# Group-norm statistics shared between the Vector and Scalar engines, with a reordered weight prologue, smaller on-chip buffers and a changed mask-move order

A Trainium2 kernel in raw Bass, reviewed for correctness before it was run.

## The reference

~~~python
import numpy as np
import jax
import jax.numpy as jnp
def _softmax(x, axis=-1):
    return jax.nn.softmax(x, axis=axis)
def _gelu(x):
    return jax.nn.gelu(x, approximate=True)
def _silu(x):
    return jax.nn.silu(x)
def _sigmoid(x):
    return jax.nn.sigmoid(x)
def _layernorm(x, axis=-1, eps=1e-5):
    m = jnp.mean(x, axis=axis, keepdims=True)
    v = jnp.var(x, axis=axis, keepdims=True)
    return (x - m) / jnp.sqrt(v + eps)
def _scatter_add(tgt, idx, src, axis=0):
    return tgt.at[idx].add(src)
def _segment_sum(src, seg, n):
    return jax.ops.segment_sum(src, seg, n)
kernel_name = 'mk_conv_preact_d1_conv_nchw128_7919fc'
def setup_inputs(seed: int = 0):
    np.random.seed(seed)
    _w = jnp.asarray
    def _rec_inputs():
        import jax
        import jax.numpy as jnp
        _gk = jax.random.key(seed)
        x = -0.0002091 + 1 * jax.random.normal(jax.random.fold_in(_gk, 1), (16, 128, 112, 112), jnp.float32)
        return x
    x = _rec_inputs()
    def _L0_conv_setup():
        import jax, jax.numpy as jnp
        import numpy as np
        BLOCK = 4
        KEEP = 2
        def nm_sparsify_last(t, m=BLOCK, n=KEEP):
            shape = t.shape
            b = t.reshape(-1, m)
            a = jnp.abs(b)
            topv, _ = jax.lax.top_k(a, n)
            thr = topv[:, n - 1:n]
            keep = (a >= thr) & (a != 0.0)
            return jnp.where(keep, b, 0.0).reshape(shape)
        def sparsify_input(x):
            xc = jnp.transpose(x, (0, 2, 3, 1))
            xc = nm_sparsify_last(xc)
            return jnp.transpose(xc, (0, 3, 1, 2))
        def sparsify_weight(w):
            wc = jnp.transpose(w, (0, 2, 3, 1))
            wc = nm_sparsify_last(wc)
            return jnp.transpose(wc, (0, 3, 1, 2))
        key = jax.random.key(seed)
        k1, k2, k3 = jax.random.split(key, 3)
        x = jax.random.normal(k1, (16, 128, 112, 112), dtype=jnp.float32)
        weight = jax.random.normal(k2, (128, 128, 3, 3), dtype=jnp.float32) * 0.05
        bias_p = jax.random.normal(k3, (128,), dtype=jnp.float32)
        return {'x': x, 'weight': weight, 'bias_p': bias_p}
    _L0_conv_all = _L0_conv_setup()
    _L0_conv_in = {k: v for k, v in _L0_conv_all.items() if k in ('weight', 'bias_p', )}
    del _L0_conv_all
    return {
        "x": x,
        "L0_conv_weight": _L0_conv_in["weight"],
        "L0_conv_bias_p": _L0_conv_in["bias_p"],
    }
def reference(x, L0_conv_weight, L0_conv_bias_p):
    import jax
    import jax.numpy as jnp
    def _L0_conv_ref(x, weight, bias_p):
        import jax, jax.numpy as jnp
        import numpy as np
        BLOCK = 4
        KEEP = 2
        def nm_sparsify_last(t, m=BLOCK, n=KEEP):
            shape = t.shape
            b = t.reshape(-1, m)
            a = jnp.abs(b)
            topv, _ = jax.lax.top_k(a, n)
            thr = topv[:, n - 1:n]
            keep = (a >= thr) & (a != 0.0)
            return jnp.where(keep, b, 0.0).reshape(shape)
        def sparsify_input(x):
            xc = jnp.transpose(x, (0, 2, 3, 1))
            xc = nm_sparsify_last(xc)
            return jnp.transpose(xc, (0, 3, 1, 2))
        def sparsify_weight(w):
            wc = jnp.transpose(w, (0, 2, 3, 1))
            wc = nm_sparsify_last(wc)
            return jnp.transpose(wc, (0, 3, 1, 2))
        xs = sparsify_input(x)
        ws = sparsify_weight(weight)
        out = jax.lax.conv_general_dilated(xs, ws, window_strides=(1, 1), padding=((1, 1), (1, 1)), lhs_dilation=(1, 1), rhs_dilation=(1, 1), dimension_numbers=('NCHW', 'OIHW', 'NCHW'), feature_group_count=1)
        return out + bias_p[None, :, None, None]
    def _gn(v, G=32, eps=1e-5):
        B_, C_, H_, W_ = v.shape
        g = v.reshape(B_, G, C_ // G, H_, W_)
        m = jnp.mean(g, axis=(2, 3, 4), keepdims=True)
        s = jnp.var(g, axis=(2, 3, 4), keepdims=True)
        return ((g - m) / jnp.sqrt(s + eps)).reshape(v.shape)
    def _ln_c(v, eps=1e-6):
        m = jnp.mean(v, axis=1, keepdims=True)
        s = jnp.var(v, axis=1, keepdims=True)
        return (v - m) / jnp.sqrt(s + eps)
    def _ln_t(v, eps=1e-5):
        m = jnp.mean(v, axis=-1, keepdims=True)
        s = jnp.var(v, axis=-1, keepdims=True)
        return (v - m) / jnp.sqrt(s + eps)
    def _to_tokens(v):
        B_, C_, H_, W_ = v.shape
        return v.reshape(B_, C_, H_ * W_).transpose(0, 2, 1)
    def _from_tokens(t, like):
        B_, C_, H_, W_ = like.shape
        return t.transpose(0, 2, 1).reshape(B_, C_, H_, W_)
    x = x + _L0_conv_ref(_gn(x), L0_conv_weight, L0_conv_bias_p)
    return x
_drawn_inputs = setup_inputs
def setup_inputs(seed=0):
    import zlib
    import numpy as np
    out = dict(_drawn_inputs(seed))
    spreads = {}
    factors = {}
    for name, (base, spread) in spreads.items():
        noise = np.random.default_rng([zlib.crc32(name.encode()), seed]).standard_normal(out[name].shape)
        drawn = base * np.exp(spread * noise) if base else spread * noise
        out[name] = jnp.asarray(drawn.astype(out[name].dtype))
    for name, factor in factors.items():
        out[name] = (out[name] * factor).astype(out[name].dtype)
    return out
~~~

## The kernel before

This version passed the check below.

~~~python
from contextlib import ExitStack
import numpy as np
import concourse.bass as bass
from concourse import mybir
ALU = mybir.AluOpType
ACT = mybir.ActivationFunctionType
F32 = mybir.dt.float32
F16 = mybir.dt.float16
U32 = mybir.dt.uint32
U8 = mybir.dt.uint8
P = 128
IMAGES, H, W = 16, 112, 112
PIX = H * W
BLOCK = 4
GROUPS = P // BLOCK
TAPS = 9
EPS = 1e-5
CHUNKS = 7
CROWS = H // CHUNKS
CPIX = CROWS * W
QUARTERS = P // GROUPS
QPIX = CPIX // QUARTERS
PAIRS = CROWS // 2
QUADS = 2
QROWS = CROWS // QUADS
QP = QROWS // 2
TPIX = QP * W
BN = 448
BNS = CPIX // BN
XSCALE = 128.0
WSCALE = 4096.0
TINY = 2.0 ** -100
MSCALE = 2.0 ** -13
def conv_kernel(nc, x, weight, bias, ident, inject, avg_chan, avg_block, out):
    x_chan = x.rearrange("b c h w -> b c (h w)")
    out_chan = out.rearrange("b c h w -> b c (h w)")
    x_block = x.rearrange("b (g j) h w -> b g j (h w)", j=BLOCK)
    w_rows = weight.rearrange("o c kh kw -> o (c kh kw)")
    bias_col = bias.rearrange("(p a) -> p a", a=1)
    with ExitStack() as ctx:
        def sb(name, shape, dt):
            return ctx.enter_context(nc.sbuf_tensor(name, shape, dt))
        def sem(name):
            return ctx.enter_context(nc.semaphore(name))
        xs = sb("xs", [P, 2, PIX], F32)
        x16 = sb("x16", [P, 2, H + 2, W], F16)
        v16 = sb("v16", [P, 2, 4, 2, PAIRS, W], F16)
        m16 = sb("m16", [P, 2, 2, TPIX], F16)
        xb = sb("xb", [P, BLOCK, QPIX], F32)
        tmp = sb("tmp", [P, BLOCK, QPIX], F32)
        mask_b = sb("mask_b", [P, BLOCK, QPIX], U8)
        mask_c = sb("mask_c", [P, CPIX], U8)
        z = sb("z", [P, CPIX], F32)
        stage = sb("stage", [P, CROWS, W], F32)
        w_hi = sb("w_hi", [P, TAPS, P], F16)
        w_lo = sb("w_lo", [P, TAPS, P], F16)
        w_sum = sb("w_sum", [P, 2, 2, 3, P], F16)
        ident_s = sb("ident_s", [P, P], F16)
        inject_s = sb("inject_s", [P, 2, P], F16)
        avg_c = sb("avg_c", [P, P], F32)
        avg_b = sb("avg_b", [P, P], F32)
        bias_s = sb("bias_s", [P, 1], F32)
        w_pow = sb("w_pow", [P, 4], F32)
        bstat = sb("bstat", [P, CHUNKS * BNS, 6], F32)
        cstat = sb("cstat", [P, 2], F32)
        small = sb("small", [P, 6], F32)
        params = sb("params", [P, 2, 3], F32)
        banks = ctx.enter_context(nc.psum_tensor("banks", [P, 2, 4, 512], F32))
        w_trans = banks[:, :, :, :].rearrange("p a b n -> p (a b) n").bitcast(F16)
        mean_c_ps = banks[:, 0, 3, TPIX:TPIX + 1]
        mean_b_ps = banks[:, 0, 3, TPIX + 1:TPIX + 2]
        var_ps = banks[:, 1, 3, TPIX:TPIX + 1]
        at = [0]
        def weight_space(n, dt=F32):
            words = n if dt == F32 else n // 2
            at[0] += words
            view = xs[:, 1, at[0] - words:at[0]]
            return view if dt == F32 else view.bitcast(dt)
        WN = P * TAPS
        wraw, wabs, wmask, wsp, wlo32 = (weight_space(WN) for _ in range(5))
        wmin, wmax = weight_space(WN // 2), weight_space(WN // 2)
        whr, wlr = weight_space(WN, F16), weight_space(WN, F16)
        outer = weight_space(WN // 3)
        wsum = [[weight_space(WN // 3, F16) for _ in range(2)] for _ in range(2)]
        turned = [(whr.rearrange("o (c t) -> o c t", t=TAPS)[:, :, n], w_hi[:, n, :]) for n in range(TAPS)]
        turned += [(wlr.rearrange("o (c t) -> o c t", t=TAPS)[:, :, n], w_lo[:, n, :]) for n in (0, 1, 2, 6, 7, 8)]
        turned += [(wsum[n][m].rearrange("o (c k) -> o c k", k=3)[:, :, k], w_sum[:, n, m, k, :])
                   for n in range(2) for m in range(2) for k in range(3)]
        WEIGHTS = len(turned)
        consts_in = sem("consts_in")
        x_loaded = [[sem(f"x_loaded{p}{k}") for k in range(CHUNKS)] for p in range(2)]
        stored = [[sem(f"stored{p}{k}") for k in range(CHUNKS)] for p in range(2)]
        xb_loaded = sem("xb_loaded")
        zeroed = sem("zeroed")
        w_step = sem("w_step")
        w_abs_done = sem("w_abs_done")
        w_ready = sem("w_ready")
        w_turned = sem("w_turned")
        w_kept = sem("w_kept")
        bn_done = sem("bn_done")
        chan_stats = sem("chan_stats")
        group_mean = sem("group_mean")
        mean_kept = sem("mean_kept")
        negmean_kept = sem("negmean_kept")
        mean_off = sem("mean_off")
        chan_var = sem("chan_var")
        group_var = sem("group_var")
        var_eps = sem("var_eps")
        root = sem("root")
        inv_root = sem("inv_root")
        root_twice = sem("root_twice")
        inv_twice = sem("inv_twice")
        scale_kept = sem("scale_kept")
        abs_done = sem("abs_done")
        pair_min = sem("pair_min")
        pair_max = sem("pair_max")
        max_of_min = sem("max_of_min")
        min_of_max = sem("min_of_max")
        thr_done = sem("thr_done")
        mask_done = sem("mask_done")
        mask_out_done = sem("mask_out_done")
        mask_moved = sem("mask_moved")
        z_done = sem("z_done")
        hi_done = sem("hi_done")
        lo_done = sem("lo_done")
        v_done = sem("v_done")
        m_done = sem("m_done")
        m_kept = sem("m_kept")
        quad_done = sem("quad_done")
        set_free = sem("set_free")
        stage_free = sem("stage_free")
        mask_dram = nc.dram_tensor("mask_dram", (QUARTERS, P * QPIX), U8).ap()
        mask_out = mask_dram.rearrange("q (g n) -> (q g) n", g=GROUPS)
        mask_in = mask_dram.rearrange("q (p n) -> p q n", n=QPIX)
        block = ctx.enter_context(nc.Block())
        def slots(eng, slot):
            def image(i, p):
                b = 2 * i + p
                for s in range(CHUNKS):
                    slot(i, b, p, s, CHUNKS * b + s)
            with eng.Fori(0, IMAGES // 2 - 1) as i:
                image(i, 0)
                image(i, 1)
            image(IMAGES // 2 - 1, 0)
            image(IMAGES // 2 - 1, 1)
        def exists(c):
            return not isinstance(c, int) or c < IMAGES * CHUNKS
        def ahead(i, p, s, n):
            m = CHUNKS * p + s + n
            return i + m // (2 * CHUNKS), m // CHUNKS % 2, m % CHUNKS
        def pix(k):
            return slice(k * CPIX, (k + 1) * CPIX)
        def rows(part, k):
            return x16[:, part, 1 + k * CROWS:1 + (k + 1) * CROWS, :].rearrange("p h w -> p (h w)")
        @block.sync
        def _(sp):
            def load_block(b, k):
                for q in range(QUARTERS):
                    px = slice(k * CPIX + q * QPIX, k * CPIX + (q + 1) * QPIX)
                    sp.dma_start(xb[GROUPS * q:GROUPS * (q + 1), :, :],
                                 x_block[b, :, :, px]).then_inc(xb_loaded, 16)
            def move_mask(c, following):
                sp.wait_ge(mask_done, c + 1)
                sp.dma_start(mask_out, mask_b[:, :, :].rearrange("p j n -> p (j n)")).then_inc(mask_out_done, 16)
                if following is not None:
                    load_block(*following)
                sp.wait_ge(mask_out_done, 16 * (c + 1))
                sp.dma_start(mask_c[:, :].rearrange("p (q n) -> p q n", q=QUARTERS), mask_in).then_inc(mask_moved, 16)
            sp.dma_start(wraw, w_rows).then_inc(consts_in, 16)
            sp.dma_start(bias_s[:, :], bias_col).then_inc(consts_in, 16)
            sp.dma_start(ident_s[:, :], ident).then_inc(consts_in, 16)
            sp.dma_start(inject_s[:, :, :], inject).then_inc(consts_in, 16)
            sp.dma_start(avg_c[:, :], avg_chan).then_inc(consts_in, 16)
            sp.dma_start(avg_b[:, :], avg_block).then_inc(consts_in, 16)
            load_block(0, 0)
            for c in range(4):
                move_mask(c, (0, c + 1))
            def slot(i, b, p, s, t):
                if exists(t + 4):
                    fi, fp, fk = ahead(i, p, s, 5)
                    move_mask(t + 4, (2 * fi + fp, fk) if exists(t + 5) else None)
            slots(sp, slot)
        @block.gpsimd
        def _(pool):
            for k in range(CHUNKS):
                pool.dma_start(xs[:, 0, pix(k)], x_chan[0, :, pix(k)]).then_inc(x_loaded[0][k], 16)
            nc.gpsimd.memset(x16[:, :, 0, :], 0.0).then_inc(zeroed, 1)
            nc.gpsimd.memset(x16[:, :, H + 1, :], 0.0).then_inc(zeroed, 1)
            pool.wait_ge(w_turned, WEIGHTS)
            for k in range(CHUNKS):
                pool.dma_start(xs[:, 1, pix(k)], x_chan[1, :, pix(k)]).then_inc(x_loaded[1][k], 16)
            def slot(i, b, p, s, t):
                pool.wait_ge(stage_free, t + 2)
                pool.dma_start(out_chan[b, :, pix(s)], xs[:, p, pix(s)]).then_inc(stored[p][s], 16)
                if exists(t + 2 * CHUNKS):
                    pool.wait_ge(stored[p][s], 16 * (i + 1))
                    pool.dma_start(xs[:, p, pix(s)], x_chan[b + 2, :, pix(s)]).then_inc(x_loaded[p][s], 16)
            slots(pool, slot)
            for p in range(2):
                for k in range(CHUNKS):
                    pool.wait_ge(stored[p][k], 16 * (IMAGES // 2))
        @block.scalar
        def _(act):
            def absolute(c, i, p, k):
                act.wait_ge(xb_loaded, 64 * (c + 1))
                if k == 0:
                    act.wait_ge(negmean_kept, 2 * i + p + 1)
                nc.scalar.activation(xb[:, :, :], xb[:, :, :], ACT.Abs, bias=params[:, p, 1:2],
                                     scale=1.0).then_inc(abs_done, 1)
            def high(c, i, p, k):
                act.wait_ge(z_done, c + 1)
                if k == 0:
                    act.wait_ge(scale_kept, 2 * i + p + 1)
                nc.scalar.activation(rows(0, k), z[:, :], ACT.Copy, scale=params[:, p, 2:3]).then_inc(hi_done, 1)
            def square_root(n):
                act.wait_ge(var_eps, n + 1)
                nc.scalar.activation(small[:, 3:4], small[:, 2:3], ACT.Sqrt).then_inc(root, 1)
            def keep_m(t, q):
                act.wait_ge(m_done, QUADS * t + q + 1)
                nc.scalar.activation(m16[:, q, :, :], banks[:, q, 2:4, 0:TPIX], ACT.Copy,
                                     scale=MSCALE).then_inc(m_kept, 1)
            def evacuate(t, q):
                act.wait_ge(quad_done, QUADS * t + q + 1)
                if q == 0:
                    act.wait_ge(stage_free, t + 1)
                dst = stage[:, q * QROWS:(q + 1) * QROWS, :].rearrange("p (r e) w -> p e r w", e=2)
                src = banks[:, q, 0:2, 0:TPIX].rearrange("p e (r w) -> p e r w", w=W)
                nc.scalar.activation(dst, src, ACT.Identity, bias=bias_s[:, 0:1],
                                     scale=w_pow[:, 3:4]).then_inc(set_free, 1)
            act.sem_inc(set_free, 2)
            act.wait_ge(consts_in, 96)
            nc.scalar.activation(wabs, wraw, ACT.Abs).then_inc(w_abs_done, 1)
            square_root(0)
            for c in range(3):
                absolute(c, 0, 0, c)
                high(c, 0, 0, c)
            absolute(3, 0, 0, 3)
            absolute(4, 0, 0, 4)
            def slot(i, b, p, s, t):
                if s == 3 and exists(t + CHUNKS):
                    square_root(b + 1)
                keep_m(t, 0)
                evacuate(t, 0)
                keep_m(t, 1)
                if exists(t + 3):
                    high(t + 3, *ahead(i, p, s, 3))
                evacuate(t, 1)
                if exists(t + 5):
                    absolute(t + 5, *ahead(i, p, s, 5))
            slots(act, slot)
        @block.vector
        def _(dve):
            V = nc.vector
            def stats(i, p, k):
                dve.wait_ge(x_loaded[p][k], 16 * (i + 1))
                for m in range(BNS):
                    px = k * CPIX + m * BN
                    ins = V.bn_stats(out=bstat[:, k * BNS + m, :], in_=xs[:, p, px:px + BN])
                ins.then_inc(bn_done, 1)
            def channel_stats():
                V.bn_aggr(out=cstat[:, :], in_=bstat[:, :, :].rearrange("p a b -> p (a b)")).then_inc(chan_stats, 1)
            def keep_means(n, p):
                dve.wait_ge(group_mean, n + 1)
                V.tensor_copy(params[:, p, 0:1], mean_c_ps).then_inc(mean_kept, 1)
                V.tensor_scalar(params[:, p, 1:2], mean_b_ps, -1.0, None, ALU.mult).then_inc(negmean_kept, 1)
                dve.wait_ge(mean_kept, n + 1)
                V.tensor_tensor(small[:, 0:1], cstat[:, 0:1], params[:, p, 0:1], ALU.subtract).then_inc(mean_off, 1)
                dve.wait_ge(mean_off, n + 1)
                V.scalar_tensor_tensor(out=small[:, 1:2], in0=small[:, 0:1], scalar=small[:, 0:1],
                                       in1=cstat[:, 1:2], op0=ALU.mult, op1=ALU.add).then_inc(chan_var, 1)
            def keep_var(n):
                dve.wait_ge(group_var, n + 1)
                V.tensor_scalar(small[:, 2:3], var_ps, EPS, None, ALU.add).then_inc(var_eps, 1)
            def keep_scale(n, p):
                dve.wait_ge(root, n + 1)
                V.reciprocal(small[:, 4:5], small[:, 3:4]).then_inc(inv_root, 1)
                dve.wait_ge(inv_root, n + 1)
                V.scalar_tensor_tensor(out=small[:, 5:6], in0=small[:, 2:3], scalar=small[:, 4:5],
                                       in1=small[:, 3:4], op0=ALU.mult, op1=ALU.add).then_inc(root_twice, 1)
                dve.wait_ge(root_twice, n + 1)
                V.reciprocal(small[:, 4:5], small[:, 5:6]).then_inc(inv_twice, 1)
                dve.wait_ge(inv_twice, n + 1)
                V.tensor_scalar(params[:, p, 2:3], small[:, 4:5], 2.0 * XSCALE, None, ALU.mult).then_inc(scale_kept, 1)
            def find_mask(c):
                dve.wait_ge(abs_done, c + 1)
                V.tensor_tensor(tmp[:, 0:2, :], xb[:, 0:2, :], xb[:, 2:4, :], ALU.min).then_inc(pair_min, 1)
                V.tensor_tensor(tmp[:, 2:4, :], xb[:, 0:2, :], xb[:, 2:4, :], ALU.max).then_inc(pair_max, 1)
                dve.wait_ge(pair_min, c + 1)
                V.tensor_tensor(tmp[:, 0, :], tmp[:, 0, :], tmp[:, 1, :], ALU.max).then_inc(max_of_min, 1)
                dve.wait_ge(pair_max, c + 1)
                V.tensor_tensor(tmp[:, 2, :], tmp[:, 2, :], tmp[:, 3, :], ALU.min).then_inc(min_of_max, 1)
                dve.wait_ge(max_of_min, c + 1)
                dve.wait_ge(min_of_max, c + 1)
                V.tensor_tensor(tmp[:, 1, :], tmp[:, 0, :], tmp[:, 2, :], ALU.max).then_inc(thr_done, 1)
                dve.wait_ge(thr_done, c + 1)
                V.tensor_tensor(mask_b[:, :, :], xb[:, :, :], tmp[:, 1:2, :].to_broadcast([P, BLOCK, QPIX]),
                                ALU.is_ge).then_inc(mask_done, 1)
            def sparse(c, i, p, k):
                dve.wait_ge(mask_moved, 16 * (c + 1))
                V.scalar_tensor_tensor(out=z[:, :], in0=xs[:, p, pix(k)], scalar=params[:, p, 0:1],
                                       in1=mask_c[:, :], op0=ALU.subtract, op1=ALU.mult).then_inc(z_done, 1)
            def low(c, i, p, k):
                dve.wait_ge(hi_done, c + 1)
                V.scalar_tensor_tensor(out=rows(1, k), in0=z[:, :], scalar=params[:, p, 2:3], in1=rows(0, k),
                                       op0=ALU.mult, op1=ALU.subtract).then_inc(lo_done, 1)
            def combine(c, i, p, k, lows):
                dve.wait_ge(lo_done, lows)
                ring = (p * CHUNKS + k) % 2
                d0, d1, d2, d3 = (x16[:, :, k * CROWS + n:k * CROWS + n + CROWS - 1:2, :] for n in range(4))
                V.tensor_tensor(v16[:, ring, 0], d0, d2, ALU.subtract)
                V.tensor_tensor(v16[:, ring, 1], d1, d2, ALU.add)
                V.tensor_tensor(v16[:, ring, 2], d2, d1, ALU.subtract)
                V.tensor_tensor(v16[:, ring, 3], d3, d1, ALU.subtract).then_inc(v_done, 1)
            def residual(t, k, p):
                dve.wait_ge(set_free, QUADS * (t + 1) + 2)
                V.tensor_tensor(xs[:, p, pix(k)], xs[:, p, pix(k)], stage[:, :, :].rearrange("p h w -> p (h w)"),
                                ALU.add).then_inc(stage_free, 1)
            dve.sem_inc(stage_free, 1)
            steps = [0]
            def step(ins, wait=True):
                steps[0] += 1
                ins.then_inc(w_step, 1)
                if wait:
                    dve.wait_ge(w_step, steps[0])
            def by_four(v):
                return v.rearrange("o (g j t) -> o g j t", j=BLOCK, t=TAPS)
            def by_two(v):
                return v.rearrange("o (g j t) -> o g j t", j=2, t=TAPS)
            def tap_row(v, n):
                return v.rearrange("o (c r k) -> o c r k", r=3, k=3)[:, :, n, :]
            dve.wait_ge(w_abs_done, 1)
            step(V.tensor_tensor(by_two(wmin), by_four(wabs)[:, :, 0:2, :], by_four(wabs)[:, :, 2:4, :], ALU.min))
            step(V.tensor_tensor(by_two(wmax), by_four(wabs)[:, :, 0:2, :], by_four(wabs)[:, :, 2:4, :], ALU.max))
            w_thr, w_min = by_two(wmin)[:, :, 0, :], by_two(wmax)[:, :, 0, :]
            step(V.tensor_tensor(w_thr, w_thr, by_two(wmin)[:, :, 1, :], ALU.max))
            step(V.tensor_tensor(w_min, w_min, by_two(wmax)[:, :, 1, :], ALU.min))
            step(V.tensor_tensor(w_thr, w_thr, w_min, ALU.max))
            for j in range(BLOCK):
                step(V.tensor_tensor(by_four(wmask)[:, :, j, :], by_four(wabs)[:, :, j, :], w_thr, ALU.is_ge),
                     wait=False)
            step(V.tensor_reduce(w_pow[:, 0:1], wabs, mybir.AxisListType.X, ALU.max))
            step(V.tensor_tensor(wsp, wraw, wmask, ALU.mult))
            step(V.tensor_scalar(w_pow[:, 0:1], w_pow[:, 0:1], TINY, None, ALU.max))
            step(V.tensor_scalar(w_pow[:, 1:2].bitcast(U32), w_pow[:, 0:1].bitcast(U32), 0x7F800000, None,
                                 ALU.bitwise_and))
            step(V.reciprocal(w_pow[:, 2:3], w_pow[:, 1:2]))
            step(V.tensor_scalar(w_pow[:, 3:4], w_pow[:, 1:2], 1.0 / (XSCALE * WSCALE), None, ALU.mult))
            step(V.tensor_scalar(wsp, wsp, w_pow[:, 2:3], WSCALE, ALU.mult, ALU.mult))
            step(V.tensor_copy(whr, wsp))
            step(V.tensor_tensor(wlo32, wsp, whr, ALU.subtract))
            step(V.tensor_copy(wlr, wlo32))
            outer3 = outer.rearrange("o (c k) -> o c k", k=3)
            for n, w in enumerate((wsp, wlo32)):
                step(V.tensor_tensor(outer3, tap_row(w, 0), tap_row(w, 2), ALU.add))
                for m, op in enumerate((ALU.add, ALU.subtract)):
                    step(V.tensor_tensor(wsum[n][m].rearrange("o (c k) -> o c k", k=3), outer3, tap_row(w, 1), op))
            dve.sem_inc(w_ready, 1)
            for n, (src, dst) in enumerate(turned):
                dve.wait_ge(w_turned, n + 1)
                V.tensor_copy(dst, w_trans[:, n % 8, 0:P]).then_inc(w_kept, 1)
            for k in range(CHUNKS):
                stats(0, 0, k)
            dve.wait_ge(bn_done, CHUNKS)
            channel_stats()
            keep_means(0, 0)
            keep_var(0)
            keep_scale(0, 0)
            dve.wait_ge(zeroed, 2)
            for c in range(3):
                find_mask(c)
                sparse(c, 0, 0, c)
                low(c, 0, 0, c)
                if c:
                    combine(c - 1, 0, 0, c - 1, c + 1)
            find_mask(3)
            for k in range(12 - CHUNKS):
                stats(0, 1, k)
            def slot(i, b, p, s, t):
                if s == 2 and exists(t + CHUNKS):
                    channel_stats()
                if s == 3 and exists(t + CHUNKS):
                    keep_var(b + 1)
                if exists(t + 3):
                    sparse(t + 3, *ahead(i, p, s, 3))
                if exists(t + 4):
                    find_mask(t + 4)
                if s == 2 and exists(t + CHUNKS):
                    keep_means(b + 1, 1 - p)
                if s == 3 and exists(t + CHUNKS):
                    keep_scale(b + 1, 1 - p)
                if exists(t + 12):
                    stats(*ahead(i, p, s, 12))
                if s == 1 and exists(t + CHUNKS):
                    dve.wait_ge(bn_done, CHUNKS * (b + 2))
                if exists(t + 3):
                    low(t + 3, *ahead(i, p, s, 3))
                if exists(t + 2):
                    dve.wait_ge(quad_done, QUADS * (t + 1))
                    combine(t + 2, *ahead(i, p, s, 2), t + 4 if exists(t + 3) else t + 3)
                residual(t, s, p)
            slots(dve, slot)
        @block.tensor
        def _(pe):
            def mean_products(n):
                pe.wait_ge(chan_stats, n + 1)
                nc.tensor.matmul(mean_c_ps, avg_c[:, :], cstat[:, 0:1], start=True, stop=True)
                nc.tensor.matmul(mean_b_ps, avg_b[:, :], cstat[:, 0:1], start=True, stop=True).then_inc(group_mean, 1)
            def var_product(n):
                pe.wait_ge(chan_var, n + 1)
                nc.tensor.matmul(var_ps, avg_c[:, :], small[:, 1:2], start=True, stop=True).then_inc(group_var, 1)
            def quad(t, p, s, q):
                r0 = s * CROWS + q * QROWS
                ring = (p * CHUNKS + s) % 2
                bank = [banks[:, q, n, 0:TPIX].rearrange("p (r w) -> p r w", w=W) for n in range(4)]
                def product(dst, w, src, dx, **flags):
                    u, v = max(0, -dx), min(W, W - dx)
                    return nc.tensor.matmul(dst[:, :, u:v], w, src[:, :, u + dx:v + dx], **flags)
                def correction(dst, kind, lo_w, hi_w, start, stop=False):
                    for dx in (0, -1, 1):
                        for part, w in ((0, lo_w), (1, hi_w)):
                            ins = product(dst, w(dx), v16[:, ring, kind, part, q * QP:(q + 1) * QP, :], dx,
                                          start=start and dx == 0 and part == 0,
                                          stop=stop and dx == 1 and part == 1)
                    return ins
                pe.wait_ge(set_free, QUADS * t + q + 1)
                for m in range(2):
                    ins = correction(bank[2 + m], 1 + m, lambda dx: w_sum[:, 1, m, dx + 1, :],
                                     lambda dx: w_sum[:, 0, m, dx + 1, :], True, True)
                ins.then_inc(m_done, 1)
                for odd in range(2):
                    for n, (dy, dx) in enumerate(sorted(((dy, dx) for dy in (-1, 0, 1) for dx in (-1, 0, 1)),
                                                        key=lambda d: d != (0, 0))):
                        r = 1 + r0 + odd + dy
                        product(bank[odd], w_hi[:, (dy + 1) * 3 + dx + 1, :], x16[:, 0, r:r + QROWS - 1:2, :], dx,
                                start=n == 0, stop=False)
                    edge = 6 * odd
                    correction(bank[odd], 3 * odd, lambda dx: w_lo[:, edge + dx + 1, :],
                               lambda dx: w_hi[:, edge + dx + 1, :], False)
                pe.wait_ge(m_kept, QUADS * t + q + 1)
                for odd in range(2):
                    for m in range(2):
                        ins = nc.tensor.matmul(banks[:, q, odd, 0:TPIX], inject_s[:, odd & m, :], m16[:, q, m, :],
                                               start=False, stop=m == 1)
                ins.then_inc(quad_done, 1)
            pe.wait_ge(w_ready, 1)
            for n, (src, dst) in enumerate(turned):
                if n >= 8:
                    pe.wait_ge(w_kept, n - 7)
                nc.tensor.transpose(w_trans[:, n % 8, 0:P], src, ident_s[:, :]).then_inc(w_turned, 1)
            pe.wait_ge(w_kept, WEIGHTS)
            mean_products(0)
            var_product(0)
            pe.wait_ge(var_eps, 1)
            def slot(i, b, p, s, t):
                pe.wait_ge(v_done, t + 1)
                more = exists(t + CHUNKS)
                if s == 3 and more:
                    pe.wait_ge(negmean_kept, b + 2)
                quad(t, p, s, 0)
                if s == 2 and more:
                    mean_products(b + 1)
                if s == 3 and more:
                    pe.wait_ge(var_eps, b + 2)
                quad(t, p, s, 1)
                if s == 2 and more:
                    var_product(b + 1)
            slots(pe, slot)
_OUT = (IMAGES, P, H, W)
def kernel(x, L0_conv_weight, L0_conv_bias_p):
    import concourse.bacc as bacc
    from concourse.bass_utils import run_bass_kernel_spmd
    nc = bacc.Bacc("TRN2", target_bir_lowering=False, num_devices=1, dynamic_dma_scratch_size=2048)
    chan, spot = np.arange(P), np.arange(P)
    eye = np.eye(P, dtype=np.float16)
    inject = eye * np.float16(0.5 / MSCALE)
    arrays = {
        "x": np.ascontiguousarray(x),
        "weight": np.ascontiguousarray(L0_conv_weight),
        "bias": np.ascontiguousarray(L0_conv_bias_p),
        "ident": eye,
        "inject": np.stack([inject, -inject], axis=1),
        "avg_chan": ((chan[:, None] // BLOCK == spot[None, :] // BLOCK) / BLOCK).astype(np.float32),
        "avg_block": ((chan[:, None] // BLOCK == spot[None, :] % GROUPS) / BLOCK).astype(np.float32),
    }
    args = [nc.dram_tensor(n, a.shape, mybir.dt.from_np(a.dtype), kind="ExternalInput").ap() for n, a in arrays.items()]
    out = nc.dram_tensor("out", _OUT, F32, kind="ExternalOutput").ap()
    conv_kernel(nc, *args, out)
    r = run_bass_kernel_spmd(nc, [arrays], core_ids=[0])
    return r.results[0]["out"]
~~~

## The change

The change takes four of the seven chunks per image off the Vector engine's `bn_stats`. The Scalar engine sums x and x² for them, shifted by a sample mean, and Vector turns the sums into (count, mean, M2) tuples that `bn_aggr` merges with its own. The weight preparation is broken up so that statistics fill its gaps and fewer steps wait. `m16`, `w_lo` and the DMA scratch shrink to make room for the new buffers, and the mask's return trip is issued before the next block load.

~~~diff
--- before.py
+++ after.py
@@ -26,8 +26,9 @@
 QP = QROWS // 2
 TPIX = QP * W
 BN = 448
 BNS = CPIX // BN
+DVE_STATS, ACT_STATS = (0, 4, 6), (1, 2, 3, 5)
 XSCALE = 128.0
 WSCALE = 4096.0
 TINY = 2.0 ** -100
 MSCALE = 2.0 ** -13
@@ -44,25 +45,31 @@
             return ctx.enter_context(nc.semaphore(name))
         xs = sb("xs", [P, 2, PIX], F32)
         x16 = sb("x16", [P, 2, H + 2, W], F16)
         v16 = sb("v16", [P, 2, 4, 2, PAIRS, W], F16)
-        m16 = sb("m16", [P, 2, 2, TPIX], F16)
+        m16 = sb("m16", [P, 2, TPIX], F16)
         xb = sb("xb", [P, BLOCK, QPIX], F32)
         tmp = sb("tmp", [P, BLOCK, QPIX], F32)
         mask_b = sb("mask_b", [P, BLOCK, QPIX], U8)
         mask_c = sb("mask_c", [P, CPIX], U8)
         z = sb("z", [P, CPIX], F32)
         stage = sb("stage", [P, CROWS, W], F32)
         w_hi = sb("w_hi", [P, TAPS, P], F16)
-        w_lo = sb("w_lo", [P, TAPS, P], F16)
+        w_lo = sb("w_lo", [P, 2, 3, P], F16)
         w_sum = sb("w_sum", [P, 2, 2, 3, P], F16)
         ident_s = sb("ident_s", [P, P], F16)
         inject_s = sb("inject_s", [P, 2, P], F16)
         avg_c = sb("avg_c", [P, P], F32)
         avg_b = sb("avg_b", [P, P], F32)
         bias_s = sb("bias_s", [P, 1], F32)
         w_pow = sb("w_pow", [P, 4], F32)
-        bstat = sb("bstat", [P, CHUNKS * BNS, 6], F32)
+        NBN = 2 * BNS * len(DVE_STATS)
+        NACT = len(ACT_STATS)
+        tuples = sb("tuples", [P, NBN + NACT, 3], F32)
+        act_sums = sb("act_sums", [P, 2, NACT], F32)
+        shift = sb("shift", [P, 1], F32)
+        tuple_tmp = sb("tuple_tmp", [P, 2, NACT], F32)
+        junk = sb("junk", [P, CPIX], F16)
         cstat = sb("cstat", [P, 2], F32)
         small = sb("small", [P, 6], F32)
         params = sb("params", [P, 2, 3], F32)
         banks = ctx.enter_context(nc.psum_tensor("banks", [P, 2, 4, 512], F32))
@@ -82,9 +89,10 @@
         whr, wlr = weight_space(WN, F16), weight_space(WN, F16)
         outer = weight_space(WN // 3)
         wsum = [[weight_space(WN // 3, F16) for _ in range(2)] for _ in range(2)]
         turned = [(whr.rearrange("o (c t) -> o c t", t=TAPS)[:, :, n], w_hi[:, n, :]) for n in range(TAPS)]
-        turned += [(wlr.rearrange("o (c t) -> o c t", t=TAPS)[:, :, n], w_lo[:, n, :]) for n in (0, 1, 2, 6, 7, 8)]
+        turned += [(wlr.rearrange("o (c t) -> o c t", t=TAPS)[:, :, n], w_lo[:, n // 6, n % 3, :])
+                   for n in (0, 1, 2, 6, 7, 8)]
         turned += [(wsum[n][m].rearrange("o (c k) -> o c k", k=3)[:, :, k], w_sum[:, n, m, k, :])
                    for n in range(2) for m in range(2) for k in range(3)]
         WEIGHTS = len(turned)
         consts_in = sem("consts_in")
@@ -96,9 +104,16 @@
         w_abs_done = sem("w_abs_done")
         w_ready = sem("w_ready")
         w_turned = sem("w_turned")
         w_kept = sem("w_kept")
+        w_in = sem("w_in")
         bn_done = sem("bn_done")
+        shift_kept = sem("shift_kept")
+        act_summed = sem("act_summed")
+        mean_part = sem("mean_part")
+        square_part = sem("square_part")
+        tuples_done = sem("tuples_done")
+        counts_set = sem("counts_set")
         chan_stats = sem("chan_stats")
         group_mean = sem("group_mean")
         mean_kept = sem("mean_kept")
         negmean_kept = sem("negmean_kept")
@@ -161,13 +176,13 @@
                                  x_block[b, :, :, px]).then_inc(xb_loaded, 16)
             def move_mask(c, following):
                 sp.wait_ge(mask_done, c + 1)
                 sp.dma_start(mask_out, mask_b[:, :, :].rearrange("p j n -> p (j n)")).then_inc(mask_out_done, 16)
+                sp.wait_ge(mask_out_done, 16 * (c + 1))
+                sp.dma_start(mask_c[:, :].rearrange("p (q n) -> p q n", q=QUARTERS), mask_in).then_inc(mask_moved, 16)
                 if following is not None:
                     load_block(*following)
-                sp.wait_ge(mask_out_done, 16 * (c + 1))
-                sp.dma_start(mask_c[:, :].rearrange("p (q n) -> p q n", q=QUARTERS), mask_in).then_inc(mask_moved, 16)
-            sp.dma_start(wraw, w_rows).then_inc(consts_in, 16)
+            sp.dma_start(wraw, w_rows).then_inc(w_in, 16)
             sp.dma_start(bias_s[:, :], bias_col).then_inc(consts_in, 16)
             sp.dma_start(ident_s[:, :], ident).then_inc(consts_in, 16)
             sp.dma_start(inject_s[:, :, :], inject).then_inc(consts_in, 16)
             sp.dma_start(avg_c[:, :], avg_chan).then_inc(consts_in, 16)
@@ -185,8 +200,10 @@
             for k in range(CHUNKS):
                 pool.dma_start(xs[:, 0, pix(k)], x_chan[0, :, pix(k)]).then_inc(x_loaded[0][k], 16)
             nc.gpsimd.memset(x16[:, :, 0, :], 0.0).then_inc(zeroed, 1)
             nc.gpsimd.memset(x16[:, :, H + 1, :], 0.0).then_inc(zeroed, 1)
+            for n in range(NACT):
+                nc.gpsimd.memset(tuples[:, NBN + n, 0:1], float(CPIX)).then_inc(counts_set, 1)
             pool.wait_ge(w_turned, WEIGHTS)
             for k in range(CHUNKS):
                 pool.dma_start(xs[:, 1, pix(k)], x_chan[1, :, pix(k)]).then_inc(x_loaded[1][k], 16)
             def slot(i, b, p, s, t):
@@ -216,9 +233,9 @@
                 act.wait_ge(var_eps, n + 1)
                 nc.scalar.activation(small[:, 3:4], small[:, 2:3], ACT.Sqrt).then_inc(root, 1)
             def keep_m(t, q):
                 act.wait_ge(m_done, QUADS * t + q + 1)
-                nc.scalar.activation(m16[:, q, :, :], banks[:, q, 2:4, 0:TPIX], ACT.Copy,
+                nc.scalar.activation(m16[:, :, :], banks[:, q, 2:4, 0:TPIX], ACT.Copy,
                                      scale=MSCALE).then_inc(m_kept, 1)
             def evacuate(t, q):
                 act.wait_ge(quad_done, QUADS * t + q + 1)
                 if q == 0:
@@ -226,40 +243,83 @@
                 dst = stage[:, q * QROWS:(q + 1) * QROWS, :].rearrange("p (r e) w -> p e r w", e=2)
                 src = banks[:, q, 0:2, 0:TPIX].rearrange("p e (r w) -> p e r w", w=W)
                 nc.scalar.activation(dst, src, ACT.Identity, bias=bias_s[:, 0:1],
                                      scale=w_pow[:, 3:4]).then_inc(set_free, 1)
+            def sums(i, p, k, square):
+                n = ACT_STATS.index(k)
+                if not square:
+                    act.wait_ge(x_loaded[p][k], 16 * (i + 1))
+                    if n == 0:
+                        act.wait_ge(shift_kept, 2 * i + p + 1)
+                before = 2 * (NACT * (2 * i + p) + n) + int(square)
+                if not isinstance(before, int) or before > 0:
+                    act.wait_ge(act_summed, before)
+                nc.scalar.activation(junk[:, :], xs[:, p, pix(k)], ACT.Square if square else ACT.Identity,
+                                     bias=shift[:, 0:1], scale=1.0,
+                                     accum_out=act_sums[:, int(square), n:n + 1]).then_inc(act_summed, 1)
             act.sem_inc(set_free, 2)
-            act.wait_ge(consts_in, 96)
+            act.wait_ge(w_in, 16)
             nc.scalar.activation(wabs, wraw, ACT.Abs).then_inc(w_abs_done, 1)
+            for k in ACT_STATS:
+                sums(0, 0, k, False)
+                sums(0, 0, k, True)
             square_root(0)
             for c in range(3):
                 absolute(c, 0, 0, c)
                 high(c, 0, 0, c)
             absolute(3, 0, 0, 3)
+            for k in ACT_STATS:
+                if k < 12 - CHUNKS:
+                    sums(0, 1, k, False)
+                    sums(0, 1, k, True)
             absolute(4, 0, 0, 4)
+            act.wait_ge(consts_in, 80)
             def slot(i, b, p, s, t):
+                stat = ahead(i, p, s, 12)
+                summed = exists(t + 12) and stat[2] in ACT_STATS
                 if s == 3 and exists(t + CHUNKS):
                     square_root(b + 1)
                 keep_m(t, 0)
                 evacuate(t, 0)
+                if summed:
+                    sums(*stat, False)
                 keep_m(t, 1)
                 if exists(t + 3):
                     high(t + 3, *ahead(i, p, s, 3))
+                if summed:
+                    sums(*stat, True)
                 evacuate(t, 1)
                 if exists(t + 5):
                     absolute(t + 5, *ahead(i, p, s, 5))
             slots(act, slot)
         @block.vector
         def _(dve):
             V = nc.vector
             def stats(i, p, k):
+                if k not in DVE_STATS:
+                    return
                 dve.wait_ge(x_loaded[p][k], 16 * (i + 1))
                 for m in range(BNS):
                     px = k * CPIX + m * BN
-                    ins = V.bn_stats(out=bstat[:, k * BNS + m, :], in_=xs[:, p, px:px + BN])
+                    at = 2 * (DVE_STATS.index(k) * BNS + m)
+                    ins = V.bn_stats(out=tuples[:, at:at + 2, :].rearrange("p a b -> p (a b)"), in_=xs[:, p, px:px + BN])
                 ins.then_inc(bn_done, 1)
+                if k == 0:
+                    dve.wait_ge(bn_done, len(DVE_STATS) * (2 * i + p) + 1)
+                    V.tensor_scalar(shift[:, :], tuples[:, 0, 1:2], -1.0, None, ALU.mult).then_inc(shift_kept, 1)
+            def finish_tuples(n):
+                dve.wait_ge(act_summed, 2 * NACT * (n + 1))
+                V.tensor_scalar(tuple_tmp[:, 0, :], act_sums[:, 0, :], 1.0 / CPIX, None, ALU.mult).then_inc(mean_part, 1)
+                dve.wait_ge(mean_part, n + 1)
+                V.tensor_tensor(tuple_tmp[:, 1, :], act_sums[:, 0, :], tuple_tmp[:, 0, :], ALU.mult).then_inc(square_part, 1)
+                V.tensor_scalar(tuples[:, NBN:, 1], tuple_tmp[:, 0, :], shift[:, 0:1], None, ALU.subtract).then_inc(tuples_done, 1)
+                dve.wait_ge(square_part, n + 1)
+                V.tensor_tensor(tuples[:, NBN:, 2], act_sums[:, 1, :], tuple_tmp[:, 1, :], ALU.subtract).then_inc(tuples_done, 1)
+            def tuples_ready(n):
+                dve.wait_ge(tuples_done, 2 * (n + 1))
+                dve.wait_ge(bn_done, len(DVE_STATS) * (n + 1))
             def channel_stats():
-                V.bn_aggr(out=cstat[:, :], in_=bstat[:, :, :].rearrange("p a b -> p (a b)")).then_inc(chan_stats, 1)
+                V.bn_aggr(out=cstat[:, :], in_=tuples[:, :, :].rearrange("p a b -> p (a b)")).then_inc(chan_stats, 1)
             def keep_means(n, p):
                 dve.wait_ge(group_mean, n + 1)
                 V.tensor_copy(params[:, p, 0:1], mean_c_ps).then_inc(mean_kept, 1)
                 V.tensor_scalar(params[:, p, 1:2], mean_b_ps, -1.0, None, ALU.mult).then_inc(negmean_kept, 1)
@@ -327,72 +387,86 @@
             def by_two(v):
                 return v.rearrange("o (g j t) -> o g j t", j=2, t=TAPS)
             def tap_row(v, n):
                 return v.rearrange("o (c r k) -> o c r k", r=3, k=3)[:, :, n, :]
-            dve.wait_ge(w_abs_done, 1)
-            step(V.tensor_tensor(by_two(wmin), by_four(wabs)[:, :, 0:2, :], by_four(wabs)[:, :, 2:4, :], ALU.min))
-            step(V.tensor_tensor(by_two(wmax), by_four(wabs)[:, :, 0:2, :], by_four(wabs)[:, :, 2:4, :], ALU.max))
             w_thr, w_min = by_two(wmin)[:, :, 0, :], by_two(wmax)[:, :, 0, :]
-            step(V.tensor_tensor(w_thr, w_thr, by_two(wmin)[:, :, 1, :], ALU.max))
-            step(V.tensor_tensor(w_min, w_min, by_two(wmax)[:, :, 1, :], ALU.min))
-            step(V.tensor_tensor(w_thr, w_thr, w_min, ALU.max))
-            for j in range(BLOCK):
-                step(V.tensor_tensor(by_four(wmask)[:, :, j, :], by_four(wabs)[:, :, j, :], w_thr, ALU.is_ge),
+            outer3 = outer.rearrange("o (c k) -> o c k", k=3)
+            def sparse_weights():
+                dve.wait_ge(w_abs_done, 1)
+                step(V.tensor_tensor(by_two(wmin), by_four(wabs)[:, :, 0:2, :], by_four(wabs)[:, :, 2:4, :], ALU.min),
                      wait=False)
-            step(V.tensor_reduce(w_pow[:, 0:1], wabs, mybir.AxisListType.X, ALU.max))
-            step(V.tensor_tensor(wsp, wraw, wmask, ALU.mult))
-            step(V.tensor_scalar(w_pow[:, 0:1], w_pow[:, 0:1], TINY, None, ALU.max))
-            step(V.tensor_scalar(w_pow[:, 1:2].bitcast(U32), w_pow[:, 0:1].bitcast(U32), 0x7F800000, None,
-                                 ALU.bitwise_and))
-            step(V.reciprocal(w_pow[:, 2:3], w_pow[:, 1:2]))
-            step(V.tensor_scalar(w_pow[:, 3:4], w_pow[:, 1:2], 1.0 / (XSCALE * WSCALE), None, ALU.mult))
-            step(V.tensor_scalar(wsp, wsp, w_pow[:, 2:3], WSCALE, ALU.mult, ALU.mult))
-            step(V.tensor_copy(whr, wsp))
-            step(V.tensor_tensor(wlo32, wsp, whr, ALU.subtract))
-            step(V.tensor_copy(wlr, wlo32))
-            outer3 = outer.rearrange("o (c k) -> o c k", k=3)
-            for n, w in enumerate((wsp, wlo32)):
-                step(V.tensor_tensor(outer3, tap_row(w, 0), tap_row(w, 2), ALU.add))
-                for m, op in enumerate((ALU.add, ALU.subtract)):
-                    step(V.tensor_tensor(wsum[n][m].rearrange("o (c k) -> o c k", k=3), outer3, tap_row(w, 1), op))
-            dve.sem_inc(w_ready, 1)
-            for n, (src, dst) in enumerate(turned):
-                dve.wait_ge(w_turned, n + 1)
-                V.tensor_copy(dst, w_trans[:, n % 8, 0:P]).then_inc(w_kept, 1)
-            for k in range(CHUNKS):
-                stats(0, 0, k)
-            dve.wait_ge(bn_done, CHUNKS)
+                step(V.tensor_tensor(by_two(wmax), by_four(wabs)[:, :, 0:2, :], by_four(wabs)[:, :, 2:4, :], ALU.max))
+                step(V.tensor_tensor(w_thr, w_thr, by_two(wmin)[:, :, 1, :], ALU.max), wait=False)
+                step(V.tensor_tensor(w_min, w_min, by_two(wmax)[:, :, 1, :], ALU.min))
+                step(V.tensor_tensor(w_thr, w_thr, w_min, ALU.max))
+                for j in range(BLOCK):
+                    step(V.tensor_tensor(by_four(wmask)[:, :, j, :], by_four(wabs)[:, :, j, :], w_thr, ALU.is_ge),
+                         wait=False)
+                step(V.tensor_reduce(w_pow[:, 0:1], wabs, mybir.AxisListType.X, ALU.max))
+                step(V.tensor_tensor(wsp, wraw, wmask, ALU.mult), wait=False)
+                step(V.tensor_scalar(w_pow[:, 0:1], w_pow[:, 0:1], TINY, None, ALU.max))
+                step(V.tensor_scalar(w_pow[:, 1:2].bitcast(U32), w_pow[:, 0:1].bitcast(U32), 0x7F800000, None,
+                                     ALU.bitwise_and))
+                step(V.reciprocal(w_pow[:, 2:3], w_pow[:, 1:2]), wait=False)
+                step(V.tensor_scalar(w_pow[:, 3:4], w_pow[:, 1:2], 1.0 / (XSCALE * WSCALE), None, ALU.mult))
+            def split_weights():
+                step(V.tensor_scalar(wsp, wsp, w_pow[:, 2:3], WSCALE, ALU.mult, ALU.mult))
+                step(V.tensor_copy(whr, wsp))
+                step(V.tensor_tensor(wlo32, wsp, whr, ALU.subtract))
+                step(V.tensor_copy(wlr, wlo32), wait=False)
+                for n, w in enumerate((wsp, wlo32)):
+                    step(V.tensor_tensor(outer3, tap_row(w, 0), tap_row(w, 2), ALU.add))
+                    for m, op in enumerate((ALU.add, ALU.subtract)):
+                        step(V.tensor_tensor(wsum[n][m].rearrange("o (c k) -> o c k", k=3), outer3, tap_row(w, 1), op),
+                             wait=m == 1)
+                dve.sem_inc(w_ready, 1)
+            def turn_weights():
+                for n, (src, dst) in enumerate(turned):
+                    dve.wait_ge(w_turned, n + 1)
+                    V.tensor_copy(dst, w_trans[:, n % 8, 0:P]).then_inc(w_kept, 1)
+            stats(0, 0, 0)
+            sparse_weights()
+            stats(0, 0, 4)
+            split_weights()
+            stats(0, 0, 6)
+            finish_tuples(0)
+            dve.wait_ge(counts_set, NACT)
+            tuples_ready(0)
+            turn_weights()
             channel_stats()
             keep_means(0, 0)
             keep_var(0)
             keep_scale(0, 0)
             dve.wait_ge(zeroed, 2)
             for c in range(3):
                 find_mask(c)
+                if c == 0:
+                    stats(0, 1, 0)
+                if c == 1:
+                    stats(0, 1, 4)
                 sparse(c, 0, 0, c)
                 low(c, 0, 0, c)
                 if c:
                     combine(c - 1, 0, 0, c - 1, c + 1)
             find_mask(3)
-            for k in range(12 - CHUNKS):
-                stats(0, 1, k)
             def slot(i, b, p, s, t):
                 if s == 2 and exists(t + CHUNKS):
-                    channel_stats()
+                    finish_tuples(b + 1)
+                    tuples_ready(b + 1)
                 if s == 3 and exists(t + CHUNKS):
                     keep_var(b + 1)
                 if exists(t + 3):
                     sparse(t + 3, *ahead(i, p, s, 3))
+                if s == 2 and exists(t + CHUNKS):
+                    channel_stats()
                 if exists(t + 4):
                     find_mask(t + 4)
                 if s == 2 and exists(t + CHUNKS):
                     keep_means(b + 1, 1 - p)
                 if s == 3 and exists(t + CHUNKS):
                     keep_scale(b + 1, 1 - p)
                 if exists(t + 12):
                     stats(*ahead(i, p, s, 12))
-                if s == 1 and exists(t + CHUNKS):
-                    dve.wait_ge(bn_done, CHUNKS * (b + 2))
                 if exists(t + 3):
                     low(t + 3, *ahead(i, p, s, 3))
                 if exists(t + 2):
                     dve.wait_ge(quad_done, QUADS * (t + 1))
@@ -432,17 +506,17 @@
                                                         key=lambda d: d != (0, 0))):
                         r = 1 + r0 + odd + dy
                         product(bank[odd], w_hi[:, (dy + 1) * 3 + dx + 1, :], x16[:, 0, r:r + QROWS - 1:2, :], dx,
                                 start=n == 0, stop=False)
-                    edge = 6 * odd
-                    correction(bank[odd], 3 * odd, lambda dx: w_lo[:, edge + dx + 1, :],
-                               lambda dx: w_hi[:, edge + dx + 1, :], False)
+                    correction(bank[odd], 3 * odd, lambda dx: w_lo[:, odd, dx + 1, :],
+                               lambda dx: w_hi[:, 6 * odd + dx + 1, :], False)
                 pe.wait_ge(m_kept, QUADS * t + q + 1)
                 for odd in range(2):
                     for m in range(2):
-                        ins = nc.tensor.matmul(banks[:, q, odd, 0:TPIX], inject_s[:, odd & m, :], m16[:, q, m, :],
+                        ins = nc.tensor.matmul(banks[:, q, odd, 0:TPIX], inject_s[:, odd & m, :], m16[:, m, :],
                                                start=False, stop=m == 1)
                 ins.then_inc(quad_done, 1)
+            pe.wait_ge(consts_in, 80)
             pe.wait_ge(w_ready, 1)
             for n, (src, dst) in enumerate(turned):
                 if n >= 8:
                     pe.wait_ge(w_kept, n - 7)
@@ -468,9 +542,9 @@
 _OUT = (IMAGES, P, H, W)
 def kernel(x, L0_conv_weight, L0_conv_bias_p):
     import concourse.bacc as bacc
     from concourse.bass_utils import run_bass_kernel_spmd
-    nc = bacc.Bacc("TRN2", target_bir_lowering=False, num_devices=1, dynamic_dma_scratch_size=2048)
+    nc = bacc.Bacc("TRN2", target_bir_lowering=False, num_devices=1, dynamic_dma_scratch_size=1024)
     chan, spot = np.arange(P), np.arange(P)
     eye = np.eye(P, dtype=np.float16)
     inject = eye * np.float16(0.5 / MSCALE)
     arrays = {
~~~

## The check

The check is the build for the chip, then a run in the instruction-level simulator with its race detector on. The run must end, and the outputs must be finite and agree with the reference within bounds. The ways it can end:

A. it passes
B. a data race: two accesses to the same memory (SBUF, PSUM or DRAM) that nothing orders, a PSUM bank conflict among them
C. a semaphore race: a wait that different increments can meet, or an increment or clear that is not ordered with a wait and can change what the wait sees
D. deadlock or hang: instructions wait on each other for ever, whether the build finds the cycle, the simulator stops, or the run times out
E. NaN or inf turns up in an output or on the way
F. wrong values: finite, but they differ from the reference by more than the check allows
G. a read of memory that was never written or still holds another tile's data, or an access out of bounds
H. the build refuses the kernel: no space, an operand or instruction that the hardware rules do not allow, or a check of the builder such as low-precision accumulation
I. the chip stops the program with an error

## The review, before the run

**Statistics formula.** `sums` accumulates x+shift and (x+shift)², with shift = −(mean of the even pixels of the first 448). `finish_tuples` forms S/1792 − shift, which is the mean. It also forms Q − S·S/1792, which is count·variance. There are 24 `bn_stats` tuples of count 224 and four of count 1792, 84 words in all. This needs `bn_aggr` to weight by count and the third field to be count·variance. `junk` is F16, but its shifted squares stay small and it is never read; `accum_out` is F32.

**`shift`.** Vector rewrites it in `stats(b+2, k=0)` at slot s=2. `finish_tuples(b+1)` in the same slot has already waited `act_summed >= 8*(b+2)`, and `tuples_ready` has waited its own reads. Scalar's first sum of image b+2 waits `shift_kept >= b+3`. Vector issues exactly one such increment per image.

**`act_sums`, `tuple_tmp`, `junk`.** The same `shift_kept` wait holds Scalar's overwrite behind all reads by `finish_tuples`. `before` runs 0, 1, …, 127 in issue order, so `junk` writes are chained. Before `tuple_tmp` is reused, `tuples_done >= 2*(n+1)` has been waited.

**`tuples`.** `bn_aggr` follows `tuples_ready`. The next image's `bn_stats` comes after `keep_means`, whose `group_mean` wait proves that `bn_aggr` ended. `bn_done` rises by three per image. Image b+1's k=6 is issued at slot s=1, before the wait at s=2. The `k == 0` wait, 3(2i+p)+1, matches.

**`xs`.** Vector no longer waits `x_loaded` for chunks 1, 2, 3 and 5. Scalar does, and `act_summed` carries that order to Vector before `sparse` first reads the image at s=4. The same wait orders Scalar's reads before `residual` overwrites the chunk.

**Deadlock.**
- Scalar's slot sums are k=5 of image b+1 at s=0, and k=1, 2, 3 of image b+2 at s=3, 4, 5. After the first slot, each needs a reload that follows a residual at least two slots old.
- The `shift_kept` needed at s=3 comes from Vector's s=2 slot, which needs only Scalar work up to s=2.
- In the prologue, image 1's sums need `shift_kept` 2. That follows `find_mask(0)`, which needs only `absolute(0)`, issued earlier.
- `finish_tuples(0)` needs nothing from the Tensor engine.

**`m16` single buffer.** `keep_m(t,1)` follows `evacuate(t,0)`, which waits `quad_done >= 2t+1`. The next slot's `keep_m` follows `evacuate(t,1)`. The injecting matmuls still wait `m_kept`.

**Weights.** Every `wait=False` step is followed by a waited step before its result is used, and `w_ready` follows a waited step. `w_lo[:, n // 6, n % 3, :]` matches `w_lo[:, odd, dx + 1, :]`. `consts_in` now totals 5·16 = 80, and both Tensor and Scalar wait for it. `wraw` has `w_in`, passed on to Vector through `w_abs_done`.

**Mask move.** `load_block` still follows `mask_done`. `sparse(c)` waits `mask_moved` before `find_mask(c+1)` rewrites `mask_b`.

**Space.** Tensors take about 226,912 bytes per partition. The Trainium skill's SBUF page gives 224 KiB, 229,376 bytes; less 1,024 of scratch that is 228,352, so there is more slack than before. By the skill's DMA page, a 128-row Pool DMA needs about nine descriptors per engine. At 16 bytes each, 1,024 bytes hold 64. Seven back-to-back loads need 63.

**Least trusted place.** `finish_tuples(0)` writes `tuples[:, NBN:, 1]` and `[:, NBN:, 2]` before `dve.wait_ge(counts_set, NACT)`. Pool's memsets fill word 0 of the same tuples with nothing ordering the two. The words interleave at stride three and share no byte, so only a detector working on bounding ranges would object. `bn_aggr` itself comes after the wait. The smaller scratch is second.

A 0.80, B 0.06, C 0.01, D 0.02, E 0.01, F 0.04, G 0.01, H 0.04, I 0.01

Forecast: A

## The result

The version passed the check.

## An earlier try

An earlier version of this change failed with a data race:

~~~text
RaceCondition: Single-core race (core 0)
WRITE(junk) without proper synchronization with prior op WRITE(junk) which is Activation instruction #2, but this WRITE is only synchronized with Activation instructions through #0.
Prior Instruction I-874 : ACT Activation wait:S[shift_kept]>=1 out=[dt.float16@junk_set:[[1792, 128], [1, 1792]], dt.float32@act_sums_set:[[8, 128], [1, 1]]] in=[dt.float32@xs_set+1792:[[25088, 128], [1, 1792]], dt.float32@shift_set:[[1, 128], [1, 1]], 1, 0] func=ActivationFunctionType.Identity  update:S[act_summed]++1
Current Instruction I-875 : ACT Activation out=[dt.float16@junk_set:[[1792, 128], [1, 1792]], dt.float32@act_sums_set+4:[[8, 128], [1, 1]]] in=[dt.float32@xs_set+1792:[[25088, 128], [1, 1792]], dt.float32@shift_set:[[1, 128], [1, 1]], 1, 0] func=ActivationFunctionType.Square  update:S[act_summed]++1
~~~

From that version to this one:

~~~diff
--- before.py
+++ after.py
@@ -250,6 +250,9 @@
                     act.wait_ge(x_loaded[p][k], 16 * (i + 1))
                     if n == 0:
                         act.wait_ge(shift_kept, 2 * i + p + 1)
+                before = 2 * (NACT * (2 * i + p) + n) + int(square)
+                if not isinstance(before, int) or before > 0:
+                    act.wait_ge(act_summed, before)
                 nc.scalar.activation(junk[:, :], xs[:, p, pix(k)], ACT.Square if square else ACT.Identity,
                                      bias=shift[:, 0:1], scale=1.0,
                                      accum_out=act_sums[:, int(square), n:n + 1]).then_inc(act_summed, 1)
@@ -512,6 +515,7 @@
                         ins = nc.tensor.matmul(banks[:, q, odd, 0:TPIX], inject_s[:, odd & m, :], m16[:, m, :],
                                                start=False, stop=m == 1)
                 ins.then_inc(quad_done, 1)
+            pe.wait_ge(consts_in, 80)
             pe.wait_ge(w_ready, 1)
             for n, (src, dst) in enumerate(turned):
                 if n >= 8:
~~~

## Which parts matter

Each of these was run through the same check:

- the change without its part at lines 331 to 385 (from `dve.wait_ge(w_abs_done, 1)`) of the kernel before: deadlocked ("DeadlockException: Deadlock detected! / simulate(): machine quiescent with 28 timeline(s) still parked — deadlock: /   core 0 I-1702: parked on SemWait { wait: SyncWait { sync_type: semaphore, id: 137, ant_name: Some("bn_done"), wait_mode: sem_ge_imm, wait_value: Some(7), wait_reg: None }, receive_overhead_ns: 7 }")

## Why

**Scalar's scratch output `junk`.** The earlier try decides this. It had no self-wait, and the detector reported the Square's write to `junk` as unordered with the Identity's write just before it, on the same engine. Issue order on Scalar was not accepted as ordering two overlapping writes, even to a buffer nothing reads.

This version computes `before = 2 * (NACT * (2 * i + p) + n) + int(square)` and waits `act_summed` for it. Image 0 gives 0 to 7. Image 1's chunks 1, 2 and 3 in the prologue give 8 to 13, and its chunk 5 in the first slot gives 14 and 15. Each value equals the number of earlier increments, so each write follows the completion of the one before. A formula one too low would leave the last write unordered; one too high would wait on itself (not run).

**Constants.** The same edit added `pe.wait_ge(consts_in, 80)`. Before the change, Scalar waited 96 on `consts_in`, and that order reached Tensor through `w_abs_done` and `w_ready`. Now Scalar's first wait is only `w_in`, so Tensor needs its own wait before the transposes read `ident_s`. The earlier try stopped on `junk`, so no run shows this second race.

**`bn_done` counts.** `stats` now returns early for four of seven chunks, so an image adds three increments. The run without the new prologue shows the mismatch. Its Vector code issues the three increments of image 0 and then reaches `dve.wait_ge(bn_done, CHUNKS)`, which needs 7. The next increments, from `stats(0, 1, k)`, stand later on the same engine. Vector is both waiter and only source, so it parks for ever. The new waits, `len(DVE_STATS) * (n + 1)` and `len(DVE_STATS) * (2 * i + p) + 1`, use the right factor.

**`shift` and `act_sums`.** In slot s=2 Vector waits `act_summed` for all eight sums of image b+1, reads them, and waits `tuples_done`. Only afterwards, in the same slot, does `stats` rewrite `shift` for image b+2. Scalar's first sum for that image waits `shift_kept`, so it cannot overwrite `act_sums` early. Moving `finish_tuples` below `stats` would break this (not run).

**`m16` with one copy.** `keep_m(t, 1)` stands after `evacuate(t, 0)`, which waits for `quad_done`, raised by the last matmul that read `m16`. `keep_m(t, 1)` also waits for `m_done`, raised by a matmul that Tensor issues after those readers, and matmuls complete in program order, so the order does not rest on `quad_done` alone (not run).

**Unwaited weight steps.** `step(..., wait=False)` is followed by a waited step before any use of its result, because the wait takes the running total. The last step before `dve.sem_inc(w_ready, 1)` is waited through `wait=m == 1`.

**Counts in `tuples`.** Pool fills word 0 of the last four tuples and `finish_tuples` fills words 1 and 2, so the strided accesses share no byte. `dve.wait_ge(counts_set, NACT)` precedes the first `bn_aggr`, and nothing rewrites word 0 later.

**Not settled.** No run isolates the mask-move order, the single `m16`, the unwaited steps or the scratch size. The pass supports the third field of a tuple being count times variance. It says less about weighting by count, because the inputs are drawn alike and the chunk means differ little.

## On a chip

`dynamic_dma_scratch_size` is halved to 1024, and a simulator pass does not show that this is enough for the Pool queue's loads and stores on a chip. The Trainium skill's page "Debugging Trainium Hangs" lists too many descriptors for that carveout as a cause of hangs; no hardware run is shown.

## The review in hindsight

The forecast was right. The step that decided it was "`before` runs 0, 1, …, 127 in issue order, so `junk` writes are chained", which closes exactly the race that stopped the earlier try. The line "`bn_done` rises by three per image" closes the mismatch seen in the run without the new prologue. The review also checked that Tensor waits `consts_in` for itself.

The place it trusted least, word 0 of the last four tuples beside words 1 and 2, drew no complaint from the detector. The review had already shown that the words are disjoint.

One argument is weaker than it reads: "1,024 bytes hold 64. Seven back-to-back loads need 63." That treats the scratch size as one ring's capacity per DMA engine. The nine descriptors come from a figure for a 1 MiB transfer, and the code says nothing of how the scratch is divided. The pass agrees with the conclusion but does not confirm that sum.

## What to carry to other kernels

When several instructions of one engine other than Tensor write the same throwaway buffer, give each write a wait on the completion of the one before, or put an explicit drain between them; the detector rejected issue order alone on Scalar. When work moves from one engine to another, recount every semaphore the old work incremented and change each wait to match, as the deadlock at `bn_done` 7 shows.
